# A change to a kernel

A Trainium2 kernel in raw Bass. Each change is traced through the code before it is run; then its result is given, and at the end why.

## The inputs

From the reference program:

~~~python
kernel_name = 'mk_perceiver_d1_seqx_r2_88ca54'
~~~

The reference program's inputs, by name, type and shape:

~~~text
x: float32 [8, 64, 512]
ctx_1024: float32 [8, 512, 512]
L0_xattn_w_cq: float32 [512]
L0_xattn_b_cq: float32 []
L0_xattn_w_c: float32 [512]
L0_xattn_b_c: float32 []
L0_xattn_w_q: float32 [512]
L0_xattn_b_q: float32 []
L0_xattn_W_l: float32 [512, 2048]
L0_xattn_b_l: float32 [512]
L0_attn_Wqkv_w: float32 [1536, 512]
L0_attn_Wqkv_b: float32 [1536]
L0_attn_conv_w: float32 [512, 512, 3]
L0_attn_conv_b: float32 [512]
L0_attn_out_w: float32 [512, 512]
L0_attn_out_b: float32 [512]
L0_ffn_gate_w: float32 [14, 512]
L0_ffn_w1: float32 [14, 512, 1024]
L0_ffn_b1: float32 [14, 1024]
L0_ffn_w2: float32 [14, 1024, 512]
L0_ffn_b2: float32 [14, 512]
~~~

## The kernel

This version passes the check below. Parts that the changes do not touch are left out, as marked.

~~~python
from contextlib import ExitStack
import concourse.bass as bass
from concourse import mybir
F32 = mybir.dt.float32
F32R = mybir.dt.float32r
I32 = mybir.dt.int32
U32 = mybir.dt.uint32
BF16 = mybir.dt.bfloat16
ALU = mybir.AluOpType
ACT = mybir.ActivationFunctionType
AX = mybir.AxisListType
P = 128
B, S = 8, 64
D = 512
# ... lines 15 to 17 left out
NT = N // P
# ... lines 19 to 22 left out
MAX_BLOCKS = E + (2 * N - 1) // P + 1
# ... lines 24 to 35 left out
def perceiver_kernel(nc, t, out):
    ctx = ExitStack()
    with ctx:
# ... lines 39 to 50 left out
        before = sb("before", [P, P])
# ... lines 52 to 65 left out
        b2_sb, b2_r = overlaid("b2_sb", "b2_r", [ROWS3, D])
        x_res = sb("x_res", [P, NT, D])
        cn, cn_hi = overlaid("cn", "cn_hi", [P, NT, D])
# ... lines 69 to 93 left out
        got = wqkv_flat[:, 0:2 * NT * D].rearrange("p (t c d) -> p t c d", t=NT, c=2)
        c_flat = c_raw[:, :, :].rearrange("p k n -> p (k n)")
        last_w, last_wT = (c_flat[:, at:at + 1024].rearrange("p (i t s) -> p i t s", i=2, t=NT) for at in (0, 1024))
# ... lines 97 to 120 left out
        ysb = A2[:, 5120:6144].rearrange("p (u d) -> p u d", u=2)
# ... lines 122 to 139 left out
        wtmp = sb("wtmp", [P, NT, E]); wselT = sb("wselT", [ROWS3, NT, P], F32R)
# ... lines 141 to 157 left out
                 [c_hi_flat[:, 0:F], c_hi_flat[:, F:2 * F],
                  w1_lo[:, 1, 2 * F:3 * F], w1_lo[:, 1, 3 * F:4 * F]]]
        ahead_raw = [[wqkv_flat[:, 0:F], wqkv_flat[:, F:2 * F], A2[:, 0:F], A2[:, F:2 * F]],
                     [c_raw_flat[:, 0:F], c_raw_flat[:, F:2 * F],
                      w1[:, 1, 2 * F:3 * F], w1[:, 1, 3 * F:4 * F]]]
        ahead_hi = [[wqkv_lo_flat[:, (2 + k) * F:(3 + k) * F] for k in range(KT)],
                    [w1_lo[:, 0, 0:F], w1_lo[:, 0, F:2 * F], w1_hi[:, 1, 2 * F:3 * F], w1_hi[:, 1, 3 * F:4 * F]]]
        wsel3 = att_f[:, 0:NT * ROWS3].rearrange("p (t e) -> p t e", t=NT)
        spread_rows = (attT[:, :, :], att[:, :].rearrange("p (t n) -> p t n", t=NT))
        slots_c = A2[:, 4096:4096 + 2 * (NT - 1) * E].rearrange("p (c t e) -> p c t e", c=2, t=NT - 1)
        bm, bv = (A2[:, at:at + OVER * E * MORE].rearrange("p (o i) -> p o i", o=OVER) for at in (6144, 6656))
        cnt = c2q[:, 3 * P:3 * P + NT * 2 * E].rearrange("p (t e) -> p t e", t=NT)
        blk_f = sb("blk_f", [P, 2, MAX_BLOCKS]); blk_i = sb("blk_i", [P, 2, MAX_BLOCKS], I32)
        steps = sb("steps", [P, 4])
        np_f = sb("np_f", [P, 4]); np_s = sb("np_s", [P, 2]); pairs_i = sb("pairs_i", [P, 2], I32)
        b1_sb = sb("b1_sb", [P, 2, FT])
        banks = ctx.enter_context(nc.psum_tensor("banks", [P, 8, 512], F32))
        pb = [banks[:, i, :] for i in range(8)]
        Z = pb[0:4]
        SC, TR, CQ, MI = pb[4:8]
        FB, PT, TB, PS, PO = pb[0:2], pb[2:4], pb[4], banks[:, 5:7, :], pb[7]
        LG = pb[6][:, 0:E]
        CNT = [pb[6][:, 32:32 + 2 * E]] + [pb[7][:, 0:2 * E]] * (NT - 1)
# ... lines 181 to 186 stand in the diff
        part_high = [sem(f"part_high{q}") for q in range(4)]; part_low = [sem(f"part_low{q}") for q in range(4)]
        conv_high, conv_low, pool_low, o_low = map(sem, ("conv_high", "conv_low", "pool_low", "o_low"))
        part_taken = sem("part_taken")
        q2c_taken, small_in = sem("q2c_taken"), sem("small_in")
        first_psum, zeros_ready = sem("first_psum"), sem("zeros_ready")
        wqkv_in, conv_in, wo_in, params_in = map(sem, ("wqkv_in", "conv_in", "wo_in", "params_in"))
        ctxT_in, ctxN_in = sem("ctxT_in"), sem("ctxN_in")
        wl_in = [sem(f"wl_in{i}") for i in range(4)]
        wl_first_in = [sem(f"wl_first_in{i}") for i in range(2)]
        w1_in, w2_in, b1_in = ([sem(f"{w}_in{u}") for u in range(2)] for w in ("w1", "w2", "b1"))
        consts, pool_step = sem("consts"), sem("pool_step")
        dve_step = sem("dve_step")
        normed, var_ready, root_ready = sem("normed"), sem("var_ready"), sem("root_ready")
        cT_psum, cT_ready, cw_ready = sem("cT_psum"), sem("cT_ready"), sem("cw_ready")
        s_psum, nmax_ready, exp_done, r_psum = map(sem, ("s_psum", "nmax_ready", "exp_done", "r_psum"))
        aT_psum, aT_ready, cq_psum, c2q_ready = map(sem, ("aT_psum", "aT_ready", "cq_psum", "c2q_ready"))
        c2qT_psum, c2qT_ready, cc_ready = map(sem, ("c2qT_psum", "c2qT_ready", "cc_ready"))
        m_ready, mT_psum, msub_ready, mexp_done = map(sem, ("m_ready", "mT_psum", "msub_ready", "mexp_done"))
        mn_ready, mn_psum, batt_ready, q2c_psum = map(sem, ("mn_ready", "mn_psum", "batt_ready", "q2c_psum"))
        cqT_ready, z_psum, pads_ready = sem("cqT_ready"), sem("z_psum"), sem("pads_ready")
        v_ready, fill_taken = sem("v_ready"), sem("fill_taken")
        filled = sem("filled")
        vx_in = [sem(f"vx_in{n}") for n in range(NT)]
# ... lines 210 to 214 left out
        before_ready, last_psum, last_taken = sem("before_ready"), sem("last_psum"), sem("last_taken")
# ... lines 216 to 226 left out
        hT_psum, gelu_done, y_psum = map(sem, ("hT_psum", "gelu_done", "y_psum"))
# ... lines 228 to 230 left out
        y_free = [sem(f"y_free{u}") for u in range(2)]
        y_gathered = [[sem(f"y_gathered{n}_{c}") for c in range(2)] for n in range(NT)]
        half_psum, half_taken = sem("half_psum"), sem("half_taken")
        clipped, out_stored = sem("clipped"), sem("out_stored")
        final_ready, final_last = sem("final_ready"), sem("final_last")
        block = ctx.enter_context(nc.Block())
        def tile(n):
            return slice(n * P, (n + 1) * P)
        def gate_bank(n):
            return pb[5] if n else TB
# ... lines 241 to 244 left out
        BEFORE = [("qk", 0, f) for f in range(0, 2 * KT, 2)]
# ... lines 246 to 250 left out
        def conv_half(i):
            return CONV_ORDER[i // 2], slice(2 * (i % 2), 2 * (i % 2) + 2), slice(
# ... lines 253 to 257 left out
        def sixth(i):
            return slice(D * i // 2, D * (i + 1) // 2)
        def sixth_hi(i):
            return qkv_hi[i // 2][:, :, D * (i % 2) // 2:D * (i % 2 + 1) // 2]
        def wl_half(i):
            at = KT * WL_ORDER[i // 2] + KT * (i % 2) // 2
            return slice(at, at + KT // 2)
# ... lines 265 to 273 left out
        def _(sp):
            def load_x(n):
                sp.dma_start(x_res[:, n, :], t["x"][tile(n), :]).then_inc(x_in[n], 16)
# ... lines 277 to 328 left out
            def load_half(b, half, arrived):
                u, at = b % 2, slice(2 * half * F, 2 * (half + 1) * F)
                sp.dma_start(w1[:, u, at].rearrange("p (k f) -> p k f", k=2),
                             t["w1"][b][:, 2 * half:2 * half + 2]) \
# ... lines 333 to 345 left out
            for u in range(2):
                sp.wait_ge(xT_psum, 3 + u)
                sp.dma_start(xg[:, u, :], rows_dram[(4 + u) * P:(5 + u) * P, :]).then_inc(xg_in[u], 16)
                sp.wait_ge(y_psum, 3 + u)
                sp.dma_start(w2[:, u, :].rearrange("p (k f) -> p k f", k=FT),
                             t["w2"][2 + u]).then_inc(w2_in[u], 16)
                sp.wait_ge(h_psum, 3 + u)
                sp.dma_start(w1[:, u, :].rearrange("p (k f) -> p k f", k=KT),
                             t["w1"][4 + u]).then_inc(w1_in[u], 16)
            pairs = pair_count(sp)
            def load_w2(b, u):
                e = expert_of(sp, b)
                sp.dma_start(w2[:, u, :].rearrange("p (k f) -> p k f", k=FT),
                             t["w2"][bass.ds(e, 1)].rearrange("o p k f -> p (o k) f")).then_inc(w2_in[u], 16)
            with sp.Fori(3, pairs) as i:
                for u in range(2):
                    sp.wait_ge(xT_psum, 2 * i + u - 1)
                    row = rows_of(sp, 2 * i + u)
                    sp.dma_start(xg[:, u, :], rows_dram.rearrange("(b p) d -> b p d", p=P)[bass.ds(row, 1)]
                                 .rearrange("o p d -> p (o d)")).then_inc(xg_in[u], 16)
                    sp.wait_ge(y_psum, 2 * i + u - 1)
                    load_w2(2 * i + u - 2, u)
                    e = expert_of(sp, 2 * i + u)
                    sp.wait_ge(h_psum, 2 * i + u - 1)
                    sp.dma_start(w1[:, u, :].rearrange("p (k f) -> p k f", k=KT),
# ... lines 371 to 386 stand in the diff
            def copy_cT(l, n):
                act.wait_ge(cT_psum, NT * l + n + 1)
                nc.scalar.activation((c_hi if l == 1 else cT)[:, :, tile(n)], turn_bank(l, n)[:, :].rearrange(
                    "p (k n) -> p k n", k=KT), ACT.Copy).then_inc(cT_ready, 1)
            def widen_first():
                act.wait_ge(small_in, 16)
                act.wait_ge(cT_ready, 1)
                for k in range(KT):
                    nc.scalar.activation(cwT[:, k, tile(0)], cT[:, k, tile(0)], ACT.Identity, bias=wq[:, k:k + 1],
                                         scale=wcq[:, k:k + 1]).then_inc(cw_ready, 1)
            def high_wl(i):
                act.wait_ge(wl_in[WL_ORDER[i // 2]] if i > 1 else wl_first_in[i], 16)
                nc.scalar.activation(wl_hi[:, wl_half(i), :], wl[:, wl_half(i), :], ACT.Copy).then_inc(wl_high, 1)
            def high_first():
                act.wait_ge(cT_psum, 1)
                nc.scalar.activation(pieces(0, 0)[:, 0], turn_bank(0, 0)[:, :].rearrange("p (k n) -> p k n", k=KT),
                                     ACT.Copy).then_inc(part_high[0], 1)
            def first_roots():
                act.wait_ge(var_ready, 1)
                nc.scalar.activation(steps[:, 0:1], eps[:, 0:1], ACT.Sqrt)
                act.wait_ge(var_ready, 2)
                nc.scalar.activation(sd[:, 0:1], mv[:, 0, 1:2], ACT.Sqrt, bias=eps[:, 0:1]).then_inc(root_ready, 1)
            def other_roots():
# ... lines 410 to 624 left out
            def high_w2(b, u, loaded):
                act.wait_ge(w2_in[u], loaded)
                for i in range(CH):
                    at = slice(2 * i * D, 2 * (i + 1) * D)
                    nc.scalar.activation(w2_hi[u][i], w2[:, u, at], ACT.Copy).then_inc(w2_high, 1)
            def store_first(b, u):
                act.wait_ge(y_taken, b + 2)
                act.dma_start(rows_dram[b * P:(b + 1) * P, :], ysb[:, u, :]).then_inc(y_free[u], 16)
            def store_y(b, u, turn=None):
                row = rows_of(act, b)
                if turn is not None:
                    act.wait_ge(y_psum, b + 3)
                    act.wait_ge(y_free[u], 16 * turn)
                    nc.scalar.activation(ysb[:, u, :], YP[:, :], ACT.Copy).then_inc(y_taken, 1)
                act.wait_ge(y_taken, b + 2)
                act.dma_start(rows_dram.rearrange("(b p) d -> b p d", p=P)[bass.ds(row, 1)]
                              .rearrange("o p d -> p (o d)"), ysb[:, u, :]).then_inc(y_free[u], 16)
# ... lines 642 to 667 left out
            last = act.value_load(pairs_i[0:1, 1:2], min_val=E // 2 - 1, max_val=MAX_BLOCKS // 2 - 1)
            gelu(2 * last + 1, 1, 16 * last + 16, True)
            act.wait_ge(y_free[1], 16 * last + 16)
            for c in range(2):
                act.wait_ge(half_psum, c + 1)
                nc.scalar.activation(ysb[:, 1, c * D // 2:(c + 1) * D // 2], HALF[c], ACT.Copy).then_inc(half_taken, 1)
                if c == 0:
                    act.wait_ge(lastT_psum, 2)
                    nc.scalar.activation(last_wT[:, 1], XT[:, :].rearrange("p (t n) -> p t n", t=NT),
                                         ACT.Copy).then_inc(half_taken, 1)
        @block.gpsimd
        def _(pool):
# ... lines 680 to 701 left out
            nc.gpsimd.memset(b2_r[:, :].bitcast(F32), 0.0).then_inc(zero_made, 1)
# ... lines 703 to 732 left out
                        nc.gpsimd.memset(o_lo[1][:, :, :, side:side + 1].bitcast(F32), 0.0).then_inc(pads_ready, 1)
                norm_probabilities(m)
            pool.wait_ge(rows_zeroed, 16)
            for n in range(NT):
                pool.wait_ge(slots_ready, n + 1)
                for c in range(2):
                    pool.indirect_dma_start(rows_dram, bass.IndirectOffsetOnAxis(ap=slot_i[:, c, n:n + 1], axis=0),
                                            cn[:, n, :], None).then_inc(scattered, 16)
            for u in range(2):
                nc.gpsimd.memset(ysb[:, u, :], 0.0).then_inc(y_free[u], 16)
            pairs = pair_count(pool)
            with pool.Fori(1, pairs) as i:
                for u in range(2):
                    e = expert_of(pool, 2 * i + u)
                    pool.wait_ge(gelu_done, 2 * i + u - 1)
                    pool.dma_start(b1_sb[:, u, :], t["b1T"][bass.ds(e, 1)].rearrange("o p f -> p (o f)")) \
                        .then_inc(b1_in[u], 16)
            pool.wait_ge(y_free[0], 16 * pairs)
            pool.sem_inc(gather_turn, 1)
            pool.wait_ge(y_free[1], 16 * pairs)
            pool.sem_inc(gather_turn, 1)
            for n in range(NT):
                for c in range(2):
# ... lines 756 to 762 stand in the diff
        @block.vector
        def _(dve):
            step = [0]
            def link(ins):
                step[0] += 1
                ins.then_inc(dve_step, 1)
                dve.wait_ge(dve_step, step[0])
            def variance(n):
                link(nc.vector.bn_stats(st[:, n, :], x_res[:, n, :]))
                nc.vector.bn_aggr(mv[:, n, :], st[:, n, :]).then_inc(var_ready, 1)
            def norm_by_root(n):
                dve.wait_ge(root_ready, 2 + n)
                link(nc.vector.reciprocal(rstd[:, n:n + 1], sd[:, n:n + 1]))
                nc.vector.tensor_scalar(cn[:, n, :], x_res[:, n, :], mv[:, n, 0:1], rstd[:, n:n + 1],
                                        ALU.subtract, ALU.mult).then_inc(normed, 1)
            def norm(n):
                link(nc.vector.bn_stats(st[:, n, :], x_res[:, n, :]))
                var, r, h = mv[:, n, 1:2], rstd[:, n:n + 1], sd[:, n:n + 1]
                link(nc.vector.bn_aggr(mv[:, n, :], st[:, n, :]))
                link(nc.vector.tensor_scalar(var, var, EPS, None, ALU.add))
                link(nc.vector.tensor_scalar(r.bitcast(I32), var.bitcast(I32), -0.5, 1597463007.0, ALU.mult, ALU.add))
                scale = 1.0
                for _ in range(3):
# ... lines 786 to 789 left out
                nc.vector.tensor_scalar(cn[:, n, :], x_res[:, n, :], mv[:, n, 0:1], r,
                                        ALU.subtract, ALU.mult).then_inc(normed, 1)
            def variance_first():
# ... lines 793 to 795 left out
                link(nc.vector.bn_stats(st[:, 0, :], x_res[:, 0, :]))
                nc.vector.bn_aggr(mv[:, 0, :], st[:, 0, :]).then_inc(var_ready, 1)
            def variance_others():
                for n in range(1, NT):
                    dve.wait_ge(x_in[n], 16)
                    link(nc.vector.bn_stats(st[:, n, :], x_res[:, n, :]))
# ... lines 802 to 805 left out
            def normalise(n):
                nc.vector.tensor_scalar(cn[:, n, :], x_res[:, n, :], mv[:, n, 0:1], rstd[:, n:n + 1],
# ... lines 808 to 812 left out
            def widen(n):
                dve.wait_ge(cT_ready, n + 1)
                for k in range(KT):
                    nc.vector.tensor_scalar(cwT[:, k, tile(n)], cT[:, k, tile(n)], wcq[:, k:k + 1], wq[:, k:k + 1],
                                            ALU.mult, ALU.add).then_inc(cw_ready, 1)
# ... lines 818 to 821 left out
            def token_sums(n):
                dve.wait_ge(r_psum, n + 1)
                dve.wait_ge(nmax_ready, n + 1)
                link(nc.vector.scalar_tensor_tensor(msum[:, n:n + 1], nmax[:, n:n + 1], -1.0, MI[:, 0:1],
                                                    ALU.mult, ALU.add))
                nc.vector.tensor_scalar(msum[:, n:n + 1], msum[:, n:n + 1], bsum[:, 0:1], None, ALU.add) \
# ... lines 828 to 834 left out
            def token_shares(n):
# ... lines 836 to 838 left out
                link(nc.vector.tensor_reduce(msb[:, :], mT[:, :, :], AX.X, ALU.add))
# ... lines 840 to 878 left out
            def add_z(n):
                dve.wait_ge(z_psum, n + 1)
                link(nc.vector.tensor_tensor(x_res[:, n, :], Z[n][:, :], x_res[:, n, :], ALU.add))
# ... lines 882 to 886 left out
            def add_bias(n):
                dve.wait_ge(normed, n + 1)
                link(nc.vector.tensor_tensor(x_res[:, n, :], x_res[:, n, :], bl_row[:, :], ALU.add))
            def split_b2():
                low, spare = b2_sb[32:32 + E, :], c_hi[32:32 + E, 0, :]
                link(nc.vector.tensor_copy(spare, low))
                link(nc.vector.tensor_tensor(b2_r[32:32 + E, :], low, spare.bitcast(F32), ALU.subtract))
                for at in (0, 64):
                    link(nc.vector.tensor_copy(b2_r[at:at + E, :], b2_sb[at:at + E, :]))
# ... lines 896 to 907 left out
            link(nc.vector.tensor_reduce(bsum[:, :], scal[:, :], AX.X, ALU.add))
# ... lines 909 to 968 left out
            link(nc.vector.tensor_scalar(beyond[:, :], expert_row[:, :], float(P * (MORE - 1)), float(P * (E - 1)),
                                         ALU.mult, ALU.add))
# ... lines 971 to 983 left out
            def sums(m):
# ... lines 985 to 987 left out
                link(nc.vector.tensor_reduce(hsum[:, m % 2, :], prb[:, m % 2], AX.X, ALU.add))
                nc.vector.reciprocal(hrec[:, m % 2, :], hsum[:, m % 2, :]).then_inc(hrec_ready, 1)
            def take_out(m):
                n = m % NT
                dve.wait_ge(o_psum, 2 * m + 2)
                for w in range(2):
# ... lines 994 to 999 left out
                    nc.vector.tensor_tensor(dst, src, bias, ALU.add).then_inc(o_ready, 1)
                if m >= NT:
                    return
                for w in range(2):
                    dve.wait_ge(o_ready, 2 * m + w + 1)
                    for hp in range(2):
                        k, b = w + 2 * hp, 2 * (n % 2)
                        at = 2 * P * w + P * hp
                        nc.vector.scalar_tensor_tensor(
# ... lines 1009 to 1011 left out
                            o_hi[:, k, 2 * n:2 * n + 2, 1:S + 1].bitcast(F32), ALU.add, ALU.subtract).then_inc(o_low, 1)
# ... lines 1013 to 1017 left out
            def add_out_bias(n):
                dve.wait_ge(normed, 2 * NT)
                link(nc.vector.tensor_tensor(x_res[:, n, :], x_res[:, n, :], ob_row[:, :], ALU.add))
            def finish(n):
                dve.wait_ge(out_psum, n + 1)
                nc.vector.tensor_tensor(x_res[:, n, :], pb[(len(FILLS) + n) % 2][:, :], x_res[:, n, :], ALU.add) \
# ... lines 1024 to 1029 left out
            def choose(n):
# ... lines 1031 to 1036 left out
                nc.vector.tensor_tensor(sel[:, n, :], oh[:, 0, n, :], oh[:, 1, n, :], ALU.add).then_inc(sel_ready, 1)
            def after_choice(n):
                nc.vector.tensor_scalar(lneg[:, n:n + 1], top[:, n, 0:1], -1.0, None, ALU.mult).then_inc(top_ready, 1)
                if n + 1 < NT:
                    dve.wait_ge(sel_ready, n + 1)
                    if n == 0:
                        ins = nc.vector.tensor_copy(sel_before[:, 1, :], sel[:, 0, :])
                    else:
                        ins = nc.vector.tensor_tensor(sel_before[:, n + 1, :], sel_before[:, n, :], sel[:, n, :],
                                                      ALU.add)
                    ins.then_inc(before_ready, 1)
                    dve.wait_ge(before_ready, n + 1)
# ... lines 1049 to 1052 left out
            def spread(n):
                link(nc.vector.scalar_tensor_tensor(rank[:, :], cnt[:, n, 0:2], 1.0, sel[:, n, 0:2],
                                                    ALU.add, ALU.mult))
                for e in range(2):
                    nc.vector.tensor_scalar(spread_rows[e][:, n, :], slot_row[:, :], rank[:, e:e + 1], None,
                                            ALU.is_equal).then_inc(spread_ready, 1)
                dve.wait_ge(spread_ready, 2 * n + 2)
            def place(n):
                pos = cnt[:, n, 0:E]
                link(nc.vector.scalar_tensor_tensor(far[:, :], pos, float(P), beyond[:, :], ALU.is_ge, ALU.mult))
                link(nc.vector.tensor_tensor(slot[:, :], pos, offset[:, :], ALU.add))
                link(nc.vector.tensor_tensor(slot[:, :], slot[:, :], far[:, :], ALU.add))
                link(nc.vector.tensor_tensor(slot_c[:, :, :], oh[:, :, n, :],
                                             slot[:, :].unsqueeze(1).to_broadcast([P, 2, E]), ALU.mult))
                link(nc.vector.tensor_reduce(slot_k[:, :, n], slot_c[:, :, :], AX.X, ALU.add))
                nc.vector.tensor_copy(slot_i[:, :, n], slot_k[:, :, n]).then_inc(slots_ready, 1)
            def place_rest():
                rest = slice(1, NT)
# ... lines 1071 to 1076 left out
                link(nc.vector.tensor_tensor(b, pos, offset[:, :].unsqueeze(1).to_broadcast(per), ALU.add))
                link(nc.vector.tensor_tensor(b, b, a, ALU.add))
                link(nc.vector.tensor_tensor(slots_c, oh[:, :, rest, :],
                                             b.unsqueeze(1).to_broadcast([P, 2, NT - 1, E]), ALU.mult))
                link(nc.vector.tensor_reduce(slot_k[:, :, rest], slots_c, AX.X, ALU.add))
                nc.vector.tensor_copy(slot_i[:, :, rest], slot_k[:, :, rest]).then_inc(slots_ready, NT - 1)
            def list_blocks():
# ... lines 1084 to 1087 left out
                link(nc.vector.tensor_tensor_scan(flat[0], ones[:, :], flat[1], 0.0, ALU.mult, ALU.add))
# ... lines 1089 to 1091 left out
                link(nc.vector.tensor_reduce(np_s[:, 0:1], np_f[:, :], AX.X, ALU.add))
                link(nc.vector.tensor_scalar(np_s[:, 1:2], np_s[:, 0:1], float(E // 2 - 1), None, ALU.add))
                link(nc.vector.tensor_scalar(np_s[:, 0:1], np_s[:, 0:1], float(E // 2), None, ALU.add))
# ... lines 1095 to 1098 left out
                for i in range(2):
                    link(nc.vector.tensor_tensor(bv, bm, flat[3 + i].unsqueeze(1).to_broadcast([P, OVER, E * MORE]),
                                                 ALU.mult))
                    link(nc.vector.tensor_reduce(blk_f[:, i, E:MAX_BLOCKS], bv, AX.X, ALU.add))
                link(nc.vector.tensor_scalar(blk_f[:, 1, E:MAX_BLOCKS], blk_f[:, 1, E:MAX_BLOCKS], -1.0,
                                             float(ROW_BLOCKS - 1), ALU.mult, ALU.add))
# ... lines 1105 to 1107 left out
            def find_last():
                dve.wait_ge(blocks_ready, 1)
                for c in range(2):
# ... lines 1111 to 1115 left out
                    link(nc.vector.tensor_reduce(base, steps[:, :], AX.X, ALU.add))
                    link(nc.vector.tensor_scalar(base, base, float(P), float(P * first - 1), ALU.mult, ALU.add))
            def last_places():
# ... lines 1119 to 1129 left out
                link(nc.vector.tensor_tensor(lpos[:, :, :], rel[:, :, 0], rel[:, :, 1], ALU.add))
                link(nc.vector.tensor_tensor(lw[:, :, :], ww[:, :, 0], ww[:, :, 1], ALU.add))
                link(nc.vector.tensor_tensor(wgot[:, :, :], shares, ww[:, 0], ALU.subtract))
                link(nc.vector.tensor_tensor(wgot[:, :, :], wgot[:, :, :], ww[:, 1], ALU.subtract))
            def split_lo(b, u, parts, done=0):
                for i, k in enumerate(parts):
                    dve.wait_ge(hi_ready, KT * b + done + i + 1)
                    part = slice(k * F, (k + 1) * F)
                    nc.vector.tensor_tensor(w1_lo[:, u, part], w1[:, u, part], w1_hi[:, u, part].bitcast(F32),
                                            ALU.subtract).then_inc(lo_ready, 1)
            def split_lo_ahead(b, parts):
                for k in parts:
                    dve.wait_ge(hi_ready, KT * b + k + 1)
                    nc.vector.tensor_tensor(ahead[b][k], ahead_raw[b][k], ahead_hi[b][k].bitcast(F32),
                                            ALU.subtract).then_inc(lo_ready, 1)
# ... lines 1145 to 1177 left out
            split_lo_ahead(0, range(2))
            take_out(3)
            softmax(4)
            split_lo_ahead(0, range(2, 3))
            sums(4)
            softmax(5)
            sums(5)
            take_out(4)
            softmax(6)
            split_lo_ahead(0, range(3, KT))
            sums(6)
            finish(0)
            take_out(5)
            norm(0)
            softmax(7)
            finish(1)
            take_out(6)
            sums(7)
            take_logits(0)
            variance(1)
            choose(0)
            after_choice(0)
            norm_by_root(1)
# ... lines 1201 to 1208 stand in the diff
            after_choice(1)
            place(0)
# ... lines 1211 to 1232 stand in the diff
                if not isinstance(b, int) or b:
                    dve.wait_ge(hT_psum, b)
                for c in range(2):
                    nc.vector.tensor_copy(hpre[:, c * 512:(c + 1) * 512], HP[u][c][:, :]).then_inc(hpre_ready, 1)
            def routing_shares():
                dve.wait_ge(lexp_done, 2 * NT)
                link(nc.vector.reciprocal(lsum[:, :], lsum[:, :]))
                link(nc.vector.tensor_tensor(top2[:, :, :], top2[:, :, :], lsum[:, :].unsqueeze(2)
                                             .to_broadcast([P, NT, 2]), ALU.mult))
                link(nc.vector.tensor_reduce(wsum[:, :], top2[:, :, :], AX.X, ALU.add))
                link(nc.vector.tensor_scalar(wsum[:, :], wsum[:, :], 1e-10, None, ALU.max))
                link(nc.vector.reciprocal(wsum[:, :], wsum[:, :]))
                link(nc.vector.tensor_tensor(wk[:, :, :], top2[:, :, :], wsum[:, :].unsqueeze(2)
                                             .to_broadcast([P, NT, 2]), ALU.mult))
                link(nc.vector.tensor_tensor(wtmp[:, :, :], oh[:, 0], wk[:, :, 0:1].to_broadcast([P, NT, E]), ALU.mult))
                link(nc.vector.tensor_tensor(wsel[:, :, :], oh[:, 1], wk[:, :, 1:2].to_broadcast([P, NT, E]), ALU.mult))
                link(nc.vector.memset(wsel3, 0.0))
                for at in (0, 32, 64):
                    ins = nc.vector.tensor_tensor(wsel3[:, :, at:at + E], wsel[:, :, :], wtmp[:, :, :], ALU.add)
                    if at < 64:
                        link(ins)
                ins.then_inc(wsel_ready, 1)
            def low_w2(b, u):
                for i in range(CH):
                    dve.wait_ge(w2_high, CH * b + i + 1)
                    at = slice(2 * i * D, 2 * (i + 1) * D)
# ... lines 1259 to 1264 left out
            def take_y(b, u, turn):
                dve.wait_ge(y_psum, b + 3)
                dve.wait_ge(y_free[u], 16 * turn)
                nc.vector.tensor_copy(ysb[:, u, :], YP[:, :]).then_inc(y_taken, 1)
# ... lines 1269 to 1283 left out
            link(nc.vector.tensor_copy(wselT[:, :, :], turned))
            nc.vector.tensor_tensor(wselT[64:ROWS3, :, :], turned[64:ROWS3], wselT[64:ROWS3, :, :].bitcast(F32),
# ... lines 1286 to 1288 left out
            low_w2(2, 0)
            low_h(2, 0)
            take_h(3, 1)
            pairs = pair_count(dve)
            with dve.Fori(2, pairs) as i:
                for u in range(2):
                    take_xT(2 * i + u, u)
                    split_lo(2 * i + u, u, range(KT))
                    low_w2(2 * i + u - 1, 1 - u)
                    low_h(2 * i + u - 1, 1 - u)
                    take_h(2 * i + u, u)
            last = dve.value_load(pairs_i[0:1, 1:2], min_val=E // 2 - 1, max_val=MAX_BLOCKS // 2 - 1)
            find_last()
            last_places()
            dve.wait_ge(y_psum, 2 * last + 2)
            for i in range(2):
                for n in range(NT):
                    ins = nc.vector.tensor_scalar(last_w[:, i, n, :], slot_row[:, :], lpos[:, i, n:n + 1],
                                                  lw[:, i, n:n + 1], ALU.is_equal, ALU.mult)
                ins.then_inc(last_ready, 1)
            take_y(2 * last, 0, last + 1)
            dve.wait_ge(lastT_psum, 1)
            nc.vector.tensor_copy(last_wT[:, 0], XT[:, :].rearrange("p (t n) -> p t n", t=NT)).then_inc(last_taken, 1)
            def add_gathered(n, c):
# ... lines 1313 to 1332 stand in the diff
            def transposes(bank, src):
                for k in range(KT):
                    ins = nc.tensor.transpose(bank[:, tile(k)], src[:, tile(k)], ident[:, :])
                return ins
            def turn_normed(l, n):
                pe.wait_ge(normed, NT * l + n + 1)
                transposes(turn_bank(l, n), cn[:, n, :]).then_inc(cT_psum, 1)
            def scores(n):
                pe.wait_ge(cw_ready, KT * (n + 1))
                pe.wait_ge(ctxT_in, 32 * (n + 1))
                if n:
                    pe.wait_ge(exp_done, n)
                for k in range(KT):
                    for j in range(2):
                        ins = mm(SC[S * j:S * (j + 1), :], cwT[:, k, n * P + S * j:n * P + S * (j + 1)],
                                 ctxT[:, j, k, :], start=(k == 0), stop=(k == KT - 1))
                ins.then_inc(s_psum, 1)
            def project(n, part, ks=range(KT)):
                pe.wait_ge(part_high[part], n + 1)
                high, low = pieces(part, n)[:, 0], pieces(part, n)[:, 1]
                if n == 0 and part == 0:
                    pe.wait_ge(wl_low, 1)
                    for k in range(2):
                        mm(Z[0][:, :], high[:, k, :], wl_hi[:, k, :], start=(k == 0), stop=False)
# ... lines 1357 to 1407 left out
            def batch_sums(n):
                pe.wait_ge(batt_ready, 2 * n + 2)
                for k in range(KT):
                    ins = mm(MI[:, Q2C + 2 * k:Q2C + 2 * k + 2], cn[:, n, tile(k)], batt[:, n, :],
# ... lines 1412 to 1478 left out
            def fill(*slot, parts=(0, 1)):
# ... lines 1480 to 1487 left out
                if what == "qk":
                    pe.wait_ge(cT_ready, NT + 2 * n + 2)
                    pe.wait_ge(qk_low, slot[2] // 2 + 1)
                    tokens = slice(2 * P * n, 2 * P * (n + 1))
# ... lines 1492 to 1513 left out
            def scores(m, half):
                n = m % NT
                if half == 0:
                    if m:
                        pe.wait_ge(sub_ready, m)
                    if m >= NT:
                        last = ("conv", n // 2, KT - 1)
                    else:
                        last = BEFORE[-1] if n < 2 else ("qk", 1, 6)
                    pe.wait_ge(fill_taken, piece(*last) + 1)
                    for b in range(2):
                        mm(PS[:, b, :], ident_bf[:, :], causal_bf[:, :, :].rearrange("p h k -> p (h k)"),
                           start=True, stop=False, skip_group_check=True)
                else:
                    pe.wait_ge(half_scored, m + 1)
                for c in range(KT):
                    for b in range(2):
                        r = 2 * half + b
                        for j in range(2):
                            rows = slice(DH * r, DH * (r + 1))
                            cols = slice(n * P + S * j, n * P + S * (j + 1))
                            at = 2 * P * half + S * c
                            ins = mm(PS[S * j:S * (j + 1), b, at:at + S], qT[rows, c, cols],
                                     kT[rows, c, cols], start=False, stop=True, skip_group_check=True)
                ins.then_inc(sc_psum if half else half_scored, 1)
# ... lines 1539 to 1569 left out
            def out_project(n, half):
                g = len(FILLS) + n
                if half == 0:
# ... lines 1573 to 1579 left out
                for k in range(half * KT // 2, (half + 1) * KT // 2):
                    ins = mm(FB[g % 2][:, :], cT[:, k, tile(n)], wo[:, k, :], start=(k == 0), stop=(k == KT - 1))
                if half:
                    ins.then_inc(out_psum, 1)
            def turn_gate(n):
# ... lines 1585 to 1590 left out
                transposes(gate_bank(n), cn[:, n, :]).then_inc(cT_psum, 1)
# ... lines 1592 to 1650 left out
            def dispatch(n, e):
                pe.wait_ge(spread_ready, 2 * n + e + 1)
                if n == 0 and e == 0:
                    pe.wait_ge(pT_ready, 4 * NT)
                    for i in range(2):
                        mm(XF[i][:, :], zero_bf[:, :], causal_bf[:, :, :].rearrange("p h k -> p (h k)"),
                           start=True, stop=False, skip_group_check=True)
                for k in range(KT):
                    ins = mm(XF[e][:, tile(k)], cn[:, n, tile(k)], spread_rows[e][:, n, :],
                             start=False, stop=(n == NT - 1), skip_group_check=True)
                if n == NT - 1:
                    ins.then_inc(xT_psum, 1)
# ... lines 1663 to 1674 left out
            scores(6, 1)
            values(5)
            out_project(0, 0)
            out_project(0, 1)
            outputs(5)
            scores(7, 0)
            out_project(1, 0)
            scores(7, 1)
            values(6)
            turn_gate(0)
            out_project(1, 1)
            outputs(6)
            gate_logits(0)
            out_project(2, 0)
            out_project(2, 1)
            values(7)
            turn_gate(1)
            counts(0)
            outputs(7)
            gate_logits(1)
            out_project(3, 0)
            out_project(3, 1)
            turn_gate(2)
# ... lines 1698 to 1711 stand in the diff
            def turn_x(b, u, loaded):
                pe.wait_ge(xg_in[u], loaded)
                pe.wait_ge(xT_ready, b)
                transposes(XT, xg[:, u, :]).then_inc(xT_psum, 1)
            def hidden(b, u, order=range(KT), done=0):
                pe.wait_ge(xT_ready, b + 1)
                if not isinstance(b, int) or b >= 2:
                    pe.wait_ge(hpre_ready, 2 * b - 2)
                first = isinstance(b, int) and b < 2
                for i, k in enumerate(order):
                    i += done
                    pe.wait_ge(lo_ready, KT * b + i + 1)
                    part = slice(k * F, (k + 1) * F)
                    high = ahead_hi[b][k] if first else w1_hi[:, u, part]
                    low = ahead[b][k] if first else w1_lo[:, u, part]
                    for c in range(2):
                        at = slice(c * 512, (c + 1) * 512)
                        mm(HP[u][c][:, :], xr[:, 0, u, k, :], high[:, at], start=(i == 0), stop=False)
                        mm(HP[u][c][:, :], xr[:, 0, u, k, :], low[:, at], start=False, stop=False)
                        ins = mm(HP[u][c][:, :], xr[:, 1, u, k, :], high[:, at], start=False,
                                 stop=(i == KT - 1))
                if done + len(order) == KT:
                    ins.then_inc(h_psum, 1)
# ... lines 1735 to 1742 left out
            def output(b, u, loaded, between=None):
# ... lines 1744 to 1755 left out
                ins.then_inc(y_psum, 1)
            def split_output(onto, b, u, at, width, between=None):
# ... lines 1758 to 1762 left out
                for f in range(G):
                    if f % 2 == 0:
                        pe.wait_ge(w2_low, CH * b + f // 2 + 1)
                    cols = slice(f * D + at, f * D + at + width)
                    own = slice(f % 2 * D + at, f % 2 * D + at + width)
# ... lines 1768 to 1771 left out
            def hidden_first():
                pe.wait_ge(xT_hi, 1)
                for k in range(KT):
                    pe.wait_ge(lo_ready, k + 1)
                    for c in range(2):
                        at = slice(c * 512, (c + 1) * 512)
# ... lines 1778 to 1785 left out
            pe.sem_inc(y_psum, 2)
# ... lines 1787 to 1795 left out
            turn_x(3, 1, 16)
            output(1, 1, 16)
            turn_hidden(2)
            pe.wait_ge(wsel_ready, 1)
            pe.wait_ge(xT_ready, 4)
            for n in range(NT):
                ins = nc.tensor.transpose(XT[0:ROWS3, tile(n)], wsel3[:, n, :], ident[:, :])
            ins.then_inc(wselT_psum, 1)
            hidden(3, 1)
            pe.wait_ge(wselT_psum, 2)
            pairs = pair_count(pe)
            with pe.Fori(2, pairs) as i:
                for u in range(2):
                    turn_x(2 * i + u, u, 16 * i)
                    output(2 * i + u - 2, u, 16 * i)
                    turn_hidden(2 * i + u - 1)
                    hidden(2 * i + u, u)
            last = pe.value_load(pairs_i[0:1, 1:2], min_val=E // 2 - 1, max_val=MAX_BLOCKS // 2 - 1)
            output(2 * last, 0, 16 * last + 16, lambda: turn_hidden(2 * last + 1))
            def turn_last(i):
                pe.wait_ge(last_ready, i + 1)
                if i:
                    pe.wait_ge(last_taken, 1)
                for n in range(NT):
# ... lines 1820 to 1827 stand in the diff
                for f in range(FT):
                    at = f * D + c * D // 2
                    ins = mm(HALF[c], hT[:, 1, f, :], w2[:, 1, at:at + D // 2], start=(f == 0), stop=(f == FT - 1))
                ins.then_inc(half_psum, 1)
                if c == 0:
# ... lines 1833 to 1847 stand in the diff
           L0_attn_out_w, L0_attn_out_b, L0_ffn_gate_w, L0_ffn_w1, L0_ffn_b1, L0_ffn_w2, L0_ffn_b2):
    import numpy as np
    import concourse.bacc as bacc
    from concourse.bass_utils import run_bass_kernel_spmd
    def by_feature(v):
        return np.ascontiguousarray(np.asarray(v).reshape(-1, P).T)
    def by_partition(a):
        a = np.asarray(a)
        lead, (rows, cols) = a.shape[:-2], a.shape[-2:]
        return np.ascontiguousarray(np.swapaxes(a.reshape(*lead, rows // P, P, cols), -3, -2))
    laid = {
        "x": np.asarray(x).reshape(N, D),
        "ctx": by_partition(ctx_1024),
        "ctxT": by_partition(np.asarray(ctx_1024).transpose(0, 2, 1)),
        "small": np.concatenate(
            [by_feature(v) for v in (L0_xattn_w_cq, L0_xattn_w_q, L0_xattn_w_c, L0_attn_conv_b, L0_attn_Wqkv_b)] +
            [np.broadcast_to(np.asarray(v).reshape(1, 1), (P, 1)) for v in (L0_xattn_b_cq, L0_xattn_b_c, L0_xattn_b_q)] +
            [by_partition(np.asarray(L0_ffn_gate_w).T).reshape(P, KT * E)], axis=1),
        "wlT": np.asarray(L0_xattn_W_l).T, "b_l": np.asarray(L0_xattn_b_l).reshape(1, D),
        "wqkvT": by_partition(np.asarray(L0_attn_Wqkv_w).T),
        "convT": by_partition(np.asarray(L0_attn_conv_w).transpose(2, 1, 0).reshape(3 * D, D)),
        "woT": by_partition(np.asarray(L0_attn_out_w).T), "out_b": np.asarray(L0_attn_out_b).reshape(1, D),
        "w1": by_partition(L0_ffn_w1), "b1T": np.asarray(L0_ffn_b1).reshape(E, FT, P).transpose(0, 2, 1),
# ... lines 1871 to 1882 left out
~~~

## The check

Each version is built for the chip and then run in the instruction-level simulator with its race detector on. The run must end, and the outputs must be finite and agree with the reference within bounds. A version can fail by a data race, a semaphore race, a deadlock, NaN or inf, wrong values, a read of memory that it has not written, or a refusal by the build. The simulator fills memory that was never written with NaN and refuses most reads of bytes that still belong to an earlier tile.

## Change 1, to the kernel above

~~~diff
--- before.py
+++ after.py
@@ -181,6 +181,7 @@
         HALF = (pb[4][:, 0:D // 2], pb[5][:, 0:D // 2])
         HP, HT, XT, YP = (pb[0:2], pb[2:4]), pb[4:6], pb[6], pb[7]
         XF = pb[2:4]
+        LAST = (pb[3], pb[7])
         x_in = [sem(f"x_in{n}") for n in range(NT)]
         qkv_high, qk_low, c_low = map(sem, ("qkv_high", "qk_low", "c_low"))
         wl_high, wl_low = sem("wl_high"), sem("wl_low")
@@ -371,16 +372,19 @@
                                  t["w1"][bass.ds(e, 1)].rearrange("o p k f -> p (o k) f")) \
                         .then_inc(w1_in[u], 16)
             last = sp.value_load(pairs_i[0:1, 1:2], min_val=E // 2 - 1, max_val=MAX_BLOCKS // 2 - 1)
-            for u in range(2):
-                sp.wait_ge(y_psum, 2 * last + u + 1)
-                load_w2(2 * last + u, u)
-            for n in range(NT):
-                if n < NT // 2:
-                    sp.wait_ge(final_ready, n + 1)
-                else:
-                    sp.wait_ge(final_last, n + 1 - NT // 2)
+            sp.wait_ge(y_psum, 2 * last + 1)
+            load_w2(2 * last, 0)
+            sp.wait_ge(y_psum, 2 * last + 2)
+            sp.wait_ge(y_free[1], 16 * last + 16)
+            load_w2(2 * last + 1, 1)
+            for n in range(NT - 1):
+                sp.wait_ge(final_ready, n + 1)
                 sp.dma_start(out[tile(n), :], got[:, n, 0, :]).then_inc(out_stored, 16)
-            sp.wait_ge(out_stored, 16 * NT)
+            for c in range(2):
+                sp.wait_ge(final_last, c + 1)
+                half = slice(c * D // 2, (c + 1) * D // 2)
+                sp.dma_start(out[tile(NT - 1), half], got[:, NT - 1, 0, half]).then_inc(out_stored, 16)
+            sp.wait_ge(out_stored, 16 * (NT + 1))
         @block.scalar
         def _(act):
             act.dma_start(small[:, :], t["small"]).then_inc(small_in, 16)
@@ -756,7 +760,7 @@
                     pool.indirect_dma_start(got[:, n, c, :], None, rows_dram,
                                             bass.IndirectOffsetOnAxis(ap=slot_i[:, c, n:n + 1], axis=0)) \
                         .then_inc(y_gathered[n][c], 16)
-            for n in range(NT // 2):
+            for n in range(NT - 1):
                 pool.wait_ge(clipped, n + 1)
                 nc.gpsimd.tensor_tensor(got[:, n, 0, :], got[:, n, 0, :], x_res[:, n, :], ALU.add) \
                     .then_inc(final_ready, 1)
@@ -1201,8 +1205,8 @@
             finish(2)
             take_counts(0)
             variance(2)
+            spread(0)
             take_out(7)
-            spread(0)
             take_logits(1)
             choose(1)
             norm_by_root(2)
@@ -1211,22 +1215,22 @@
             finish(3)
             variance(3)
             take_counts(1)
+            spread(1)
             norm_by_root(3)
             take_logits(2)
             choose(2)
             after_choice(2)
-            spread(1)
             take_counts(2)
             spread(2)
             take_logits(3)
             choose(3)
-            after_choice(3)
-            split_lo_ahead(1, range(1))
             take_counts(3)
             spread(3)
             take_xT(0, 0)
+            after_choice(3)
             place_rest()
             take_xT(1, 1)
+            split_lo_ahead(1, range(1))
             split_lo_ahead(1, range(1, KT))
             def take_h(b, u):
                 dve.wait_ge(h_psum, b + 1)
@@ -1313,20 +1317,22 @@
                 dve.wait_ge(y_gathered[n][c], 16)
                 link(nc.vector.scalar_tensor_tensor(cn[:, n, :], got[:, n, c, :], wgot[:, c, n:n + 1],
                                                     cn[:, n, :], ALU.mult, ALU.add))
-            def close(n):
-                y = got[:, n, 0, :]
-                dve.wait_ge(last_psum, n + 1)
-                link(nc.vector.tensor_tensor(y, pb[n][:, :], cn[:, n, :], ALU.add))
+            def close(n, at=slice(0, D), done=0):
+                y = got[:, n, 0, at]
+                dve.wait_ge(last_psum, n + done + 1)
+                link(nc.vector.tensor_tensor(y, (LAST[done] if n == NT - 1 else pb[n])[:, at], cn[:, n, at], ALU.add))
                 nc.vector.tensor_scalar(y, y, CLIP, -CLIP, ALU.min, ALU.max).then_inc(clipped, 1)
             for n in range(NT):
                 add_gathered(n, 0)
                 add_gathered(n, 1)
-            for n in range(NT):
+            for n in range(NT - 1):
                 close(n)
-                if n >= NT // 2:
-                    y = got[:, n, 0, :]
-                    dve.wait_ge(clipped, n + 1)
-                    nc.vector.tensor_tensor(y, y, x_res[:, n, :], ALU.add).then_inc(final_last, 1)
+            for c in range(2):
+                half = slice(c * D // 2, (c + 1) * D // 2)
+                close(NT - 1, half, c)
+                y = got[:, NT - 1, 0, half]
+                dve.wait_ge(clipped, NT + c)
+                nc.vector.tensor_tensor(y, y, x_res[:, NT - 1, half], ALU.add).then_inc(final_last, 1)
         @block.tensor
         def _(pe):
             mm = nc.tensor.matmul
@@ -1698,14 +1704,14 @@
             counts(1)
             dispatch(0, 0)
             gate_logits(2)
+            dispatch(0, 1)
             turn_gate(3)
-            dispatch(0, 1)
             counts(2)
+            dispatch(1, 0)
             gate_logits(3)
-            dispatch(1, 0)
             dispatch(1, 1)
+            dispatch(2, 0)
             counts(3)
-            dispatch(2, 0)
             dispatch(2, 1)
             dispatch(3, 0)
             dispatch(3, 1)
@@ -1820,8 +1826,10 @@
                     ins = nc.tensor.transpose(XT[:, tile(n)], last_w[:, i, n, :], ident[:, :])
                 ins.then_inc(lastT_psum, 1)
             turn_last(0)
-            for n in range(NT):
+            for n in range(NT - 1):
                 mm(pb[n][:, :], wselT[:, n, :], b2_r[:, :], start=True, stop=False, skip_group_check=True)
+            left, right = slice(0, D // 2), slice(D // 2, D)
+            mm(LAST[0][:, left], wselT[:, NT - 1, :], b2_r[:, left], start=True, stop=False, skip_group_check=True)
             pe.wait_ge(gelu_done, 2 * last + 2)
             pe.wait_ge(w2_in[1], 16 * last + 16)
             for c in range(2):
@@ -1833,15 +1841,22 @@
                     turn_last(1)
             pe.wait_ge(last_taken, 1)
             pe.wait_ge(y_taken, 2 * last + 2)
+            mm(LAST[1][:, right], wselT[:, NT - 1, :], b2_r[:, right], start=True, stop=False, skip_group_check=True)
             for n in range(NT):
-                mm(pb[n][:, :], last_wT[:, 0, n, :], ysb[:, 0, :], start=False, stop=False, skip_group_check=True)
+                if n < NT - 1:
+                    mm(pb[n][:, :], last_wT[:, 0, n, :], ysb[:, 0, :], start=False, stop=False, skip_group_check=True)
                 for c in range(2):
+                    if n == NT - 1:
+                        half = slice(c * D // 2, (c + 1) * D // 2)
+                        mm(LAST[c][:, half], last_wT[:, 0, n, :], ysb[:, 0, half], start=False, stop=False,
+                           skip_group_check=True)
                     if n == 0:
                         pe.wait_ge(half_taken, 2 + c)
                     half = slice(c * D // 2, (c + 1) * D // 2)
-                    ins = mm(pb[n][:, half], last_wT[:, 1, n, :], ysb[:, 1, half], start=False, stop=True,
+                    ins = mm((LAST[c] if n == NT - 1 else pb[n])[:, half], last_wT[:, 1, n, :], ysb[:, 1, half], start=False, stop=True,
                              skip_group_check=True)
-                ins.then_inc(last_psum, 1)
+                    if n == NT - 1 or c:
+                        ins.then_inc(last_psum, 1)
 _NAMES = ["x", "ctx", "ctxT", "small", "wlT", "b_l", "wqkvT", "convT", "woT", "out_b", "w1", "b1T", "w2", "b2"]
 def kernel(x, ctx_1024, L0_xattn_w_cq, L0_xattn_b_cq, L0_xattn_w_c, L0_xattn_b_c, L0_xattn_w_q, L0_xattn_b_q,
            L0_xattn_W_l, L0_xattn_b_l, L0_attn_Wqkv_w, L0_attn_Wqkv_b, L0_attn_conv_w, L0_attn_conv_b,
~~~

### Trace

1. Hunks in order.
- H1: `LAST = (pb[3], pb[7])`; pb[7] is also `YP`.
- H2 (SP): new `y_free[1]` wait before the last w2 load; stores become three whole tiles on `final_ready` and two halves on `final_last`; `out_stored` target 16*(NT+1).
- H3 (Pool): residual add for n in 0..NT-2.
- H4, H5 (DVE): `spread(0)`, `spread(1)` earlier; `after_choice(3)`, `split_lo_ahead(1, range(1))` later.
- H6 (DVE): `close` takes a column range and `LAST[done]`; waits on `last_psum`, `clipped`.
- H7 (PE): `dispatch` calls moved against `turn_gate(3)`, `gate_logits(3)`, `counts(3)`.
- H8 (PE): bias matmul of tile 3 reduced to `LAST[0][:, left]`.
- H9 (PE): `LAST[1][:, right]` opened; tile 3 accumulated by halves; `last_psum` increments changed.

2. Sizes. B*S = 512 tokens and the calls run to tile 3, so NT = 4. Write L for `last`; `pairs` = L+1, from `E // 2 - 1` against `E // 2`.

3. `last_psum` counts. `if n == NT - 1 or c` gives n=0,1,2 at c=1 (values 1,2,3), then n=3 c=0 (4) and c=1 (5). `close(0..2)` waits 1,2,3. `close(3, half, 0)` waits 4 and `close(3, half, 1)` waits 5. These match. While DVE reads pb[3] after 4, PE writes pb[7], a different bank.

4. `clipped` and the finals. `close` gives 1,2,3, then 4 and 5. DVE waits `NT + c` = 4, 5. Pool waits 1,2,3 and makes `final_ready` 3. SP waits `final_ready` 1..3 and `final_last` 1,2. Five stores give 80 = 16*5. Each half store reads only the columns its add wrote. The counts agree.

5. Accumulation in pb[3] and pb[7]. pb[3] left: bias with start=True, then `ysb[:, 0, left]`, then `ysb[:, 1, left]`. pb[7] right gets the same three. The Trainium skill, PSUM, says a first matmul clears the written-bits of its own bank only. No other start=True matmul hits pb[3] or pb[7] in between: HALF is pb[4], pb[5] and XT is pb[6]. `half_taken` 2 and 3 are waited at n=0, before every tile-3 read. The sums are complete.

6. Is pb[7] free when `mm(LAST[1][:, right], ..., start=True)` runs? It follows `pe.wait_ge(y_taken, 2 * last + 2)`. Block b is stored after `y_taken >= b + 2`, so the copy of block b makes y_taken b+2. This fits an offset of one beside `pe.sem_inc(y_psum, 2)`, where block b makes y_psum b+3. `take_y(2 * last, 0, last + 1)` waits y_psum 2L+3 and copies YP for block 2L, making 2L+2. The same wait already guards PE's read of `ysb[:, 0, :]`, the destination of that copy, so it is the copy's completion. Block 2L+1 goes to HALF, so no later YP reader is printed. The wait closes it.

7. New wait `sp.wait_ge(y_free[1], 16 * last + 16)`: is it reachable?
- Pool's memset gives 16, and each stored odd block adds 16. Blocks 1,3,..,2L-1 are L stores, so the total is 16L+16.
- ACT waits on the identical value and Pool waits `16 * pairs`, so this is the final count.
- Does the store of block 2L-1 need SP's later `load_w2(2L+1, 1)`? It needs y_psum 2L+2, from `output(2L-1)` in PE's loop, with w2 loaded in SP's loop.
- On ACT, `gelu(2 * last + 1, 1, 16 * last + 16, True)` comes after the left-out lines 642 to 667, and the position of the last `store_y` there is not printed.
- In the passing code ACT passes its `y_free[1]` wait right after that gelu. Gelu's `16 * last + 16` argument could be `b1_in` or `w2_in`. The printed Pool loop brings `b1_in[1]` up through i = L.
- A cycle needs a w2_in[1] wait of 16L+16 on ACT ahead of that store. The last block's PE matmuls read raw `w2[:, 1, ...]`, and `high_w2` feeds only the split path. No cycle shows in the printed lines.
- The value is terminal, so the wait is unambiguous.

8. Order cycle in the moved DVE and PE calls.
- DVE: take_counts(0), spread(0), take_out(7), and later finish(3), take_counts(1), spread(1), norm_by_root(3), take_logits(2), choose(2), after_choice(2), take_counts(2), spread(2), take_logits(3), choose(3), take_counts(3), spread(3).
- PE: counts(1), dispatch(0,0), gate_logits(2), dispatch(0,1), turn_gate(3), counts(2), dispatch(1,0), gate_logits(3), dispatch(1,1), dispatch(2,0), counts(3), dispatch(2,1), dispatch(3,*).
- dispatch(0,1) waits spread_ready 2, given by spread(0) early.
- dispatch(1,0) waits 3, from spread(1), which needs only counts(1).
- dispatch(2,0) waits 5, from spread(2), which needs counts(2), already issued. It now precedes counts(3), and nothing on DVE before spread(2) needs counts(3).
- counts(3) needs choose(3), after gate_logits(3), already issued.
- No cycle appears.

9. Does `spread(0)` before `take_out(7)` overwrite live data? It writes `attT[:, 0, :]` and `att[:, 0:P]`, plus `rank`. `take_out` reads PSUM and writes the o/cT buffers. Its lines 994 to 999 and the definitions of `att` and `attT` are left out. What take_out(7) adds as ordering is `o_psum >= 16`, that is PE past outputs(7). Without it spread(0) is ordered after counts(0), which follows values(7) and turn_gate(1) on PE. On PE, only outputs(7) loses its ordering. By name `att`/`attT` belong to the cross-attention stage (`aT_psum`, `aT_ready`), long finished. Whether outputs(7) reads an alias of them is not printed.

10. `cnt` hand-over. `spread(0)` reads `cnt[:, 0, 0:2]` after take_counts(0) and variance(2), whose linked `bn_stats` lies between. `spread(1)` now follows take_counts(1) directly. The Trainium skill, VectorE, warns that a same-engine read-after-write needs a semaphore. The body of take_counts is left out. `take_counts(2); spread(2)` and `take_counts(3); spread(3)` stand adjacent before the change, so the function must end in a wait or link for those calls. A different path for n=1 is not printed. `sel[:, 1]` is waited by after_choice(1) through `sel_ready`.

11. `after_choice(3)` moved past spread(3). For n=3, `n + 1 < NT` is false, so the printed body writes only `lneg` from `top` and increments `top_ready`. It never waited `sel_ready` for n=3. In the old order, what separated choose(3)'s unlinked write of `sel[:, 3]` from spread(3) was take_counts(3). take_counts(3) waits on PE's counts(3), which consumes `sel` and so follows `sel_ready` 4; that chain remains. Lines 1049 to 1052 are left out. ACT's consumer of `top_ready` 4 could delay `hi_ready` or a copy. after_choice(3) still precedes `split_lo_ahead(1, ...)` but now follows take_xT(0, 0), whose body is left out. A hang needs take_xT(0,0) to wait on ACT work queued behind `top_ready` 4, which is not shown.

12. `split_lo_ahead(1, range(1))` then `range(1, KT)` increments `lo_ready` in order 5,6,7,8 as before. `hidden(1, ...)` needs `xT_ready` 2 first, from take_xT(1,1), which now comes earlier. There is no cycle.

13. Dispatch banks. XF = pb[2], pb[3] are opened in dispatch(0,0), whose position is unchanged. The interleaved turn_gate, gate_logits and counts use pb[4..7]. No bits are cleared in XF.

14. Legality. Half slices are 256 fp32 wide, each DVE op has one PSUM input, and Pool touches SBUF only. No space is added.

15. Weighing. No printed line gives a certain fault. The riskiest new access is the start=True matmul into pb[7], shared with YP, and `pe.wait_ge(y_taken, 2 * last + 2)` closes it. The remaining risk lies in left-out code: the `att` aliases (step 9), then the ACT order (steps 7 and 11). The forecast is a pass.

Verdict before the run: it passes the check (chance of passing: 70 in 100).

### Result

The version passed the check.

## Why change 1 passed

A near version failed with a data race:

~~~text
PsumBankConflict: PSUM bank conflict (core 0): DVE READ(banks) and the earlier PE WRITE(banks) both use PSUM bank 3, partitions 0-31, and nothing orders them: the earlier instruction is PE instruction #2365 and engine DVE is only synchronized with PE instructions through #2363.
Prior Instruction I-4572 :  PE Matmult out=[dt.float32@banks_set+1792:[[4096, 128], [1, 256]]] in=[dt.float32@A2_set+5888:[[8256, 128], [1, 256]], dt.float32@c_raw_set+1920:[[2048, 128], [1, 128]]] start_tensor_calc=False stop_tensor_calc=True tile_size=(128, 128) tile_position=(0, 0)  update:S[last_psum]++1
[cut]
~~~

From that version to this one:

~~~diff
--- before.py
+++ after.py
@@ -182,4 +182,5 @@
         HP, HT, XT, YP = (pb[0:2], pb[2:4]), pb[4:6], pb[6], pb[7]
         XF = pb[2:4]
+        LAST = (pb[3], pb[7])
         x_in = [sem(f"x_in{n}") for n in range(NT)]
         qkv_high, qk_low, c_low = map(sem, ("qkv_high", "qk_low", "c_low"))
@@ -1320,5 +1321,5 @@
                 y = got[:, n, 0, at]
                 dve.wait_ge(last_psum, n + done + 1)
-                link(nc.vector.tensor_tensor(y, pb[n][:, at], cn[:, n, at], ALU.add))
+                link(nc.vector.tensor_tensor(y, (LAST[done] if n == NT - 1 else pb[n])[:, at], cn[:, n, at], ALU.add))
                 nc.vector.tensor_scalar(y, y, CLIP, -CLIP, ALU.min, ALU.max).then_inc(clipped, 1)
             for n in range(NT):
@@ -1826,6 +1827,8 @@
                 ins.then_inc(lastT_psum, 1)
             turn_last(0)
-            for n in range(NT):
+            for n in range(NT - 1):
                 mm(pb[n][:, :], wselT[:, n, :], b2_r[:, :], start=True, stop=False, skip_group_check=True)
+            left, right = slice(0, D // 2), slice(D // 2, D)
+            mm(LAST[0][:, left], wselT[:, NT - 1, :], b2_r[:, left], start=True, stop=False, skip_group_check=True)
             pe.wait_ge(gelu_done, 2 * last + 2)
             pe.wait_ge(w2_in[1], 16 * last + 16)
@@ -1839,4 +1842,5 @@
             pe.wait_ge(last_taken, 1)
             pe.wait_ge(y_taken, 2 * last + 2)
+            mm(LAST[1][:, right], wselT[:, NT - 1, :], b2_r[:, right], start=True, stop=False, skip_group_check=True)
             for n in range(NT):
                 if n < NT - 1:
@@ -1845,10 +1849,10 @@
                     if n == NT - 1:
                         half = slice(c * D // 2, (c + 1) * D // 2)
-                        mm(pb[n][:, half], last_wT[:, 0, n, :], ysb[:, 0, half], start=False, stop=False,
+                        mm(LAST[c][:, half], last_wT[:, 0, n, :], ysb[:, 0, half], start=False, stop=False,
                            skip_group_check=True)
                     if n == 0:
                         pe.wait_ge(half_taken, 2 + c)
                     half = slice(c * D // 2, (c + 1) * D // 2)
-                    ins = mm(pb[n][:, half], last_wT[:, 1, n, :], ysb[:, 1, half], start=False, stop=True,
+                    ins = mm((LAST[c] if n == NT - 1 else pb[n])[:, half], last_wT[:, 1, n, :], ysb[:, 1, half], start=False, stop=True,
                              skip_group_check=True)
                     if n == NT - 1 or c:
~~~

The weakest place is tile 3, now closed in halves: `close(NT - 1, half, 0)` waits for `last_psum` 4 while PE still issues the right-half matmuls that give 5. The Trainium skill, PSUM, sets the rule: two engines must be kept apart per bank and quadrant, even on disjoint columns; it measured an error status and wrong reads for such collisions.

The near version kept both halves in `pb[3]`. The write in the message, `banks_set+1792`, is 3*512+256, the right half of bank 3. Its inputs `A2_set+5888` (5120+512+256) and `c_raw_set+1920` (1024+512+384) are `ysb[:, 1, half]` at c=1 and `last_wT[:, 1, 3, :]`. The message orders DVE only through #2363, two PE instructions before #2365. In the printed loop that is the last left-half matmul, which raises `last_psum` to 4, and the only PSUM read DVE makes between its waits for 4 and 5 is the left-half add in `close`.

`LAST = (pb[3], pb[7])` moves the right half to bank 7, so that read meets no PE write in bank 3. Bank 7 is also `YP`; it is opened after `pe.wait_ge(y_taken, 2 * last + 2)`, which marks the copy of block `2 * last` out of `YP`. Before the change, `last_psum` rose once per tile, after both halves, which protected the whole-bank read. A chip run of either version: not run.

The trace in hindsight. Step 3 decided it: DVE reads pb[3] after `last_psum` 4 while PE writes pb[7]. Steps 5 and 6 closed the use of pb[7]. Step 15 ranked that opening riskiest; the near run points at step 3's pair.

Step 8 is false in "needs only counts(1)": `spread(1)` also stands behind `finish(3)`, which waits `out_psum` 4; `out_project(3, 1)` precedes `counts(1)` on PE, so no cycle follows.

Steps 6, 7, 9, 10, 11 and 13 rested partly on left-out lines or names. For this simulated run, the result settles the `att` alias (9), the `cnt` hand-over (10) and the ACT order (7, 11).

To carry over. When a PSUM tile is handed to a reader in column halves, check that the half being read and the half PE is still writing lie in different banks. Also check that the borrowed bank's last reader is waited for before its `start=True` matmul.
